# Two edge-convolution layers over a graph, then residual and layer normalisation

A Trainium2 kernel in raw Bass, and a series of changes to it. Each change is traced through the code, then its result is given.

The kernel first finds, for each block of 336 nodes, up to 128 edges that are not the final self-loop of a node, using windows of `src` and `dst`, `max` and `match_replace` on VectorE. Each of the two layers then walks 149 steps of 672 nodes: `sync` loads and stores rows, GPSIMD gathers edge endpoints, TensorE transposes and multiplies, ScalarE applies `Relu` and `Sqrt`, and VectorE builds one-hot matrices and normalises. The final self-loops are computed densely from the node rows, and the other edges are added by a one-hot matmul into the same PSUM group. SBUF buffers have two slots chosen by the parity of the step, and the loop is peeled at both ends around a `Fori` of two steps per pass. Explicit semaphores, counted by step number, order every engine against the others and VectorE against itself.

## The reference

~~~python
import numpy as np
import jax
import jax.numpy as jnp
def _softmax(x, axis=-1):
    return jax.nn.softmax(x, axis=axis)
def _gelu(x):
    return jax.nn.gelu(x, approximate=True)
def _silu(x):
    return jax.nn.silu(x)
def _sigmoid(x):
    return jax.nn.sigmoid(x)
def _layernorm(x, axis=-1, eps=1e-05):
    m = jnp.mean(x, axis=axis, keepdims=True)
    v = jnp.var(x, axis=axis, keepdims=True)
    return (x - m) / jnp.sqrt(v + eps)
def _scatter_add(tgt, idx, src, axis=0):
    return tgt.at[idx].add(src)
def _segment_sum(src, seg, n):
    return jax.ops.segment_sum(src, seg, n)
kernel_name = 'mk_gnn_resnorm_d1_gnn_r64_75a801'
def setup_inputs(seed: int=0):
    np.random.seed(seed)
    _w = jnp.asarray
    def _rec_inputs():
        import jax
        import jax.numpy as jnp
        _gk = jax.random.key(seed)
        x = -0.000202 + 1 * jax.random.normal(jax.random.fold_in(_gk, 1), (100000, 128), jnp.float32)
        _s = jax.random.randint(jax.random.fold_in(_gk, 2), (12500,), 0, 100000, jnp.int32)
        _d = jax.random.randint(jax.random.fold_in(_gk, 3), (12500,), 0, 100000, jnp.int32)
        _loop = jnp.arange(100000, dtype=jnp.int32)
        src = jnp.concatenate([_s, _d, _loop])
        dst = jnp.concatenate([_d, _s, _loop])
        _o = jnp.argsort(dst, stable=True)
        src = src[_o]
        dst = dst[_o]
        return (x, src, dst)
    x, src, dst = _rec_inputs()
    def _L0_gnn_setup():
        import jax, jax.numpy as jnp
        import numpy as np
        N, E, C = (50000, 9375, 128)
        BN_EPS = 1e-05
        NORM_EPS = 1e-12
        def _edgeconv(x, src, dst, wa, ba, g, be, rm, rv, wb, bb):
            x_i = x[dst]
            x_j = x[src]
            m = jnp.concatenate([x_i, x_j - x_i], axis=-1)
            m = jax.nn.relu(m @ wa.T + ba)
            m = (m - rm) * (g * jax.lax.rsqrt(rv + BN_EPS)) + be
            m = m @ wb.T + bb
            return jax.ops.segment_sum(m, dst, num_segments=x.shape[0])
        def _lin(k, fan_in, shape):
            bound = 1.0 / np.sqrt(fan_in)
            return jax.random.uniform(k, shape, jnp.float32, -bound, bound)
        key = jax.random.key(seed)
        ks = jax.random.split(key, 16)
        inp = {'x': jax.random.normal(ks[0], (N, C), jnp.float32), 'edge_index': jax.random.randint(ks[1], (2, E), 0, N, jnp.int64)}
        inp['w1a'] = _lin(ks[2], 2 * C, (C, 2 * C))
        inp['b1a'] = _lin(ks[3], 2 * C, (C,))
        inp['g1'] = jnp.ones((C,), jnp.float32) + 0.1 * jax.random.normal(ks[4], (C,))
        inp['be1'] = 0.1 * jax.random.normal(ks[5], (C,))
        inp['rm1'] = 0.1 * jax.random.normal(ks[6], (C,))
        inp['rv1'] = 0.5 + jax.random.uniform(ks[7], (C,))
        inp['w1b'] = _lin(ks[8], C, (C, C))
        inp['b1b'] = _lin(ks[9], C, (C,))
        inp['w2a'] = _lin(ks[10], 2 * C, (C, 2 * C))
        inp['b2a'] = _lin(ks[11], 2 * C, (C,))
        inp['g2'] = jnp.ones((C,), jnp.float32) + 0.1 * jax.random.normal(ks[12], (C,))
        inp['be2'] = 0.1 * jax.random.normal(ks[13], (C,))
        inp['rm2'] = 0.1 * jax.random.normal(ks[14], (C,))
        inp['rv2'] = 0.5 + jax.random.uniform(ks[15], (C,))
        k2 = jax.random.split(ks[15], 2)
        inp['w2b'] = _lin(k2[0], C, (C, C))
        inp['b2b'] = _lin(k2[1], C, (C,))
        return inp
    _L0_gnn_all = _L0_gnn_setup()
    _L0_gnn_in = {k: v for k, v in _L0_gnn_all.items() if k in ('w1a', 'b1a', 'g1', 'be1', 'rm1', 'rv1', 'w1b', 'b1b', 'w2a', 'b2a', 'g2', 'be2', 'rm2', 'rv2', 'w2b', 'b2b')}
    del _L0_gnn_all
    return {'x': x, 'src': src, 'dst': dst, 'L0_gnn_w1a': _L0_gnn_in['w1a'], 'L0_gnn_b1a': _L0_gnn_in['b1a'], 'L0_gnn_g1': _L0_gnn_in['g1'], 'L0_gnn_be1': _L0_gnn_in['be1'], 'L0_gnn_rm1': _L0_gnn_in['rm1'], 'L0_gnn_rv1': _L0_gnn_in['rv1'], 'L0_gnn_w1b': _L0_gnn_in['w1b'], 'L0_gnn_b1b': _L0_gnn_in['b1b'], 'L0_gnn_w2a': _L0_gnn_in['w2a'], 'L0_gnn_b2a': _L0_gnn_in['b2a'], 'L0_gnn_g2': _L0_gnn_in['g2'], 'L0_gnn_be2': _L0_gnn_in['be2'], 'L0_gnn_rm2': _L0_gnn_in['rm2'], 'L0_gnn_rv2': _L0_gnn_in['rv2'], 'L0_gnn_w2b': _L0_gnn_in['w2b'], 'L0_gnn_b2b': _L0_gnn_in['b2b']}
def reference(x, src, dst, L0_gnn_w1a, L0_gnn_b1a, L0_gnn_g1, L0_gnn_be1, L0_gnn_rm1, L0_gnn_rv1, L0_gnn_w1b, L0_gnn_b1b, L0_gnn_w2a, L0_gnn_b2a, L0_gnn_g2, L0_gnn_be2, L0_gnn_rm2, L0_gnn_rv2, L0_gnn_w2b, L0_gnn_b2b):
    import jax
    import jax.numpy as jnp
    def _L0_gnn_ref(x, edge_index, w1a, b1a, g1, be1, rm1, rv1, w1b, b1b, w2a, b2a, g2, be2, rm2, rv2, w2b, b2b):
        import jax, jax.numpy as jnp
        import numpy as np
        N, E, C = (50000, 9375, 128)
        BN_EPS = 1e-05
        NORM_EPS = 1e-12
        def _edgeconv(x, src, dst, wa, ba, g, be, rm, rv, wb, bb):
            x_i = x[dst]
            x_j = x[src]
            m = jnp.concatenate([x_i, x_j - x_i], axis=-1)
            m = jax.nn.relu(m @ wa.T + ba)
            m = (m - rm) * (g * jax.lax.rsqrt(rv + BN_EPS)) + be
            m = m @ wb.T + bb
            return jax.ops.segment_sum(m, dst, num_segments=x.shape[0])
        def _lin(k, fan_in, shape):
            bound = 1.0 / np.sqrt(fan_in)
            return jax.random.uniform(k, shape, jnp.float32, -bound, bound)
        src, dst = (edge_index[0], edge_index[1])
        h = _edgeconv(x, src, dst, w1a, b1a, g1, be1, rm1, rv1, w1b, b1b)
        h = jax.nn.relu(h)
        h = h / jnp.maximum(jnp.linalg.norm(h, axis=-1, keepdims=True), NORM_EPS)
        return _edgeconv(h, src, dst, w2a, b2a, g2, be2, rm2, rv2, w2b, b2b)
    edge_index = jnp.stack([src, dst])
    x = _layernorm(x + _L0_gnn_ref(x, edge_index, L0_gnn_w1a, L0_gnn_b1a, L0_gnn_g1, L0_gnn_be1, L0_gnn_rm1, L0_gnn_rv1, L0_gnn_w1b, L0_gnn_b1b, L0_gnn_w2a, L0_gnn_b2a, L0_gnn_g2, L0_gnn_be2, L0_gnn_rm2, L0_gnn_rv2, L0_gnn_w2b, L0_gnn_b2b), axis=-1)
    return x
_drawn_inputs = setup_inputs
def setup_inputs(seed=0):
    import zlib
    import numpy as np
    out = dict(_drawn_inputs(seed))
    spreads = {}
    factors = {'L0_gnn_w1a': 3.807,
     'L0_gnn_b1a': 8.0,
     'L0_gnn_g1': 8.0,
     'L0_gnn_be1': 8.0,
     'L0_gnn_rm1': 8.0,
     'L0_gnn_rv1': 8.0,
     'L0_gnn_w1b': 3.382,
     'L0_gnn_b1b': 8.0,
     'L0_gnn_w2a': 2.746,
     'L0_gnn_b2a': 3.126,
     'L0_gnn_g2': 7.302,
     'L0_gnn_rv2': 4.043}
    for name, (base, spread) in spreads.items():
        noise = np.random.default_rng([zlib.crc32(name.encode()), seed]).standard_normal(out[name].shape)
        drawn = base * np.exp(spread * noise) if base else spread * noise
        out[name] = jnp.asarray(drawn.astype(out[name].dtype))
    for name, factor in factors.items():
        out[name] = (out[name] * factor).astype(out[name].dtype)
    return out
~~~

## The kernel

This version passes the check below.

~~~python
from contextlib import ExitStack
from types import SimpleNamespace
import concourse.bass as bass
from concourse import mybir
ALU = mybir.AluOpType
ACT = mybir.ActivationFunctionType
F32 = mybir.dt.float32
BF16 = mybir.dt.bfloat16
I32 = mybir.dt.int32
BN_EPS = 1e-5
LN_EPS = 1e-5
NORM_EPS = 1e-12
PN = 112
TILES = 3
SUB = PN * TILES
HALVES = 2
STEP = SUB * HALVES
SLOTS = 128
ROW = 125
WROWS = 5
WIN = ROW * WROWS
def exists(i, back):
    return not isinstance(i, int) or i >= back
def gnn_kernel(nc, x, src, dst, weights, out):
    N, C = x.shape
    E = src.shape[0]
    ERWS = E // ROW
    STEPS = -(-N // STEP)
    NSUB = STEPS * HALVES
    SETS = -(-NSUB // 128)
    LAST = STEPS - 1
    assert E % ROW == 0 and C == 128 and STEPS % 2 == 1 and SUB + SLOTS + 1 <= WIN - ROW
    OVERLAP = STEPS * STEP - N
    assert OVERLAP % 2 == 0
    def node0(i):
        return N - STEP if isinstance(i, int) and i == LAST else i * STEP
    def rows_of(t, i):
        return t[bass.ds(node0(i), STEP), :].rearrange("(s p t) c -> p s (t c)", s=HALVES, t=TILES)
    h_dram = nc.dram_tensor("h_dram", (N, C), F32, kind="Internal").ap()
    src_rows = src.rearrange("(r e) -> r e", e=ROW)
    dst_rows = dst.rearrange("(r e) -> r e", e=ROW)
    with ExitStack() as ctx:
        def sb(name, shape, dt=F32):
            return ctx.enter_context(nc.sbuf_tensor(name, shape, dt))
        def sem(name):
            return ctx.enter_context(nc.semaphore(name))
        ident = sb("ident", [128, 128])
        ones_bf = sb("ones_bf", [128, 128], BF16)
        diff_iota = sb("diff_iota", [128, 128])
        node_iota = sb("node_iota", [128, TILES, PN])
        wa_raw = sb("wa_raw", [128, 2, 2 * C])
        wb_raw = sb("wb_raw", [128, 2, C])
        wl_t = sb("wl_t", [128, 2, C])
        wr_t = sb("wr_t", [128, 2, C])
        wd_t = sb("wd_t", [128, 2, C])
        wb_t = sb("wb_t", [128, 2, C])
        wp = sb("wp", [128, 2, C])
        cols = sb("cols", [128, 2, 5])
        bn_s = sb("bn_s", [128, 2])
        bn_t = sb("bn_t", [128, 2])
        bn_u = sb("bn_u", [128, 2])
        bb_row = sb("bb_row", [1, 2, C])
        v_row = sb("v_row", [1, 2, C])
        v_part = sb("v_part", [1, 3, 2, C], BF16)
        v_rest = sb("v_rest", [1, 2, 2, C])
        v_rows = sb("v_rows", [128, 2, C], BF16)
        row_first_i = sb("row_first_i", [128, 8], I32)
        row_first = sb("row_first", [128, 8])
        base_row = sb("base_row", [128, 128 * SETS])
        base_gap = sb("base_gap", [128, 128 * SETS])
        base_col = sb("base_col", [128, SETS])
        base_cgap = sb("base_cgap", [128, SETS])
        below = sb("below", [128, 8, 128 * SETS], BF16)
        win_row = sb("win_row", [128, SETS])
        win_idx = sb("win_idx", [128, SETS, WROWS], I32)
        win_src_i = sb("win_src_i", [128, SETS, WIN], I32)
        win_dst_i = sb("win_dst_i", [128, SETS, WIN], I32)
        win_src = sb("win_src", [128, SETS, WIN])
        win_dst = sb("win_dst", [128, SETS, WIN])
        win_a = sb("win_a", [128, SETS, WIN])
        win_b = sb("win_b", [128, SETS, WIN])
        packed = sb("packed", [128, SETS, WIN - 1], I32)
        found = sb("found", [128, SETS, SLOTS])
        found_i = sb("found_i", [128, 2, SETS, SLOTS], I32)
        found_f = sb("found_f", [128, 3, SETS, SLOTS])
        edge_idx = sb("edge_idx", [128, NSUB // 2, 4], I32)
        edge_loc = sb("edge_loc", [128, 128 * SETS])
        x_in = sb("x_in", [PN, 2, HALVES, TILES * C])
        res_in = sb("res_in", [PN, 2, HALVES, TILES * C])
        idx_now = sb("idx_now", [128, 2, 4], I32)
        loc_now = sb("loc_now", [128, 2, HALVES])
        gathered = sb("gathered", [128, 2, 4, C])
        x_t = sb("x_t", [128, 2, STEP])
        g_t = sb("g_t", [128, 2, 4 * SLOTS])
        act_t = sb("act_t", [128, 2, STEP])
        msg_t = sb("msg_t", [128, 2, HALVES * SLOTS])
        msg_out = sb("msg_out", [128, 2, HALVES, C])
        onehot = sb("onehot", [128, 2, HALVES, SUB])
        z_relu = sb("z_relu", [PN, 2, HALVES * TILES, C])
        squares = sb("squares", [PN, 2, HALVES * TILES, C])
        sumsq = sb("sumsq", [PN, 2, HALVES * TILES])
        sumsq_min = sb("sumsq_min", [PN, 2, HALVES * TILES])
        root = sb("root", [PN, 2, HALVES * TILES])
        rinv = sb("rinv", [PN, 2, HALVES * TILES])
        y_out = sb("y_out", [PN, 2, HALVES * TILES, C])
        stats = sb("stats", [PN, 2, HALVES * TILES, 6])
        meanvar = sb("meanvar", [PN, 2, HALVES * TILES, 2])
        ps_x = ctx.enter_context(nc.psum_tensor("ps_x", [128, HALVES, 512], F32))
        ps_u = ctx.enter_context(nc.psum_tensor("ps_u", [128, HALVES, 512], F32))
        ps_z = ctx.enter_context(nc.psum_tensor("ps_z", [128, HALVES, 512], F32))
        ps_g = ctx.enter_context(nc.psum_tensor("ps_g", [128, 512], F32))
        ps_e = ctx.enter_context(nc.psum_tensor("ps_e", [128, 512], F32))
        weights_loaded = sem("weights_loaded")
        first_loaded = sem("first_loaded")
        consts_made = sem("consts_made")
        dve_setup = sem("dve_setup")
        act_setup = sem("act_setup")
        w_turned = sem("w_turned")
        v_made = sem("v_made")
        v_split = sem("v_split")
        v_moved = sem("v_moved")
        rows_below = sem("rows_below")
        rows_counted = sem("rows_counted")
        win_idx_made = sem("win_idx_made")
        win_loaded = [sem(f"win_loaded{s}") for s in range(SETS)]
        found_made = sem("found_made")
        found_turned = sem("found_turned")
        index_made = sem("index_made")
        def layer(n):
            L = SimpleNamespace(
                **{what: sem(f"{what}_{n}") for what in (
                    "idx_staged", "gathers_begun",
                    "xt_ps", "gt_ps", "u_ps", "pre_ps", "mout_ps", "z0_ps", "z1_ps",
                    "xt_made", "loc_made", "onehot_made", "mout_made",
                    "sums_made", "sums_begun", "sums_min", "rinv_made", "out_made", "z0_added", "z1_added",
                    "gt_made", "act_made", "msg_made", "z0_relued", "z1_relued", "root_made")})
            L.n = n
            L.x_loaded = [sem(f"x_loaded_{n}_{s}") for s in range(2)]
            L.res_loaded = [sem(f"res_loaded_{n}_{s}") for s in range(2)]
            L.rows_gathered = [sem(f"rows_gathered_{n}_{s}") for s in range(2)]
            L.stored = [sem(f"stored_{n}_{s}") for s in range(2)]
            L.z_read = (L.z0_relued, L.z1_relued) if n == 0 else (L.z0_added, L.z1_added)
            L.z_ps = (L.z0_ps, L.z1_ps)
            return L
        layers = [layer(0), layer(1)]
        IN = (x, h_dram)
        OUT = (h_dram, out)
        def loads(i):
            return (i // 2 + 1) * 16
        def slot_loads(i, slot):
            return loads(i) if isinstance(i, int) else (i - slot) * 8 + 16
        def over_steps(eng, step):
            step(0, 0)
            step(1, 1)
            with eng.Fori(2, LAST - 1, 2) as i:
                step(i, 0)
                step(i + 1, 1)
        block = ctx.enter_context(nc.Block())
        @block.sync
        def _(sp):
            sp.dma_start(row_first_i[0:ERWS // 8, :],
                         dst.rearrange("(p c e) -> p c e", c=8, e=ROW)[:, :, 0],
                         allow_slow_non_contiguous=True).then_inc(first_loaded, 16)
            for n, w in enumerate(weights):
                sp.dma_start(wa_raw[:, n, :], w["wa"]).then_inc(weights_loaded, 16)
                sp.dma_start(wb_raw[:, n, :], w["wb"]).then_inc(weights_loaded, 16)
                sp.dma_start(bb_row[0:1, n, :], w["bb"].rearrange("(a c) -> a c", a=1)).then_inc(weights_loaded, 16)
                for k, name in enumerate(("ba", "g", "be", "rm", "rv")):
                    sp.dma_start(cols[:, n, k:k + 1], w[name].rearrange("(c a) -> c a", a=1),
                                 allow_slow_non_contiguous=True).then_inc(weights_loaded, 16)
            sp.wait_ge(v_split, 1)
            for k in range(3):
                sp.dma_start(v_rows[k:k + 1, :, :], v_part[0:1, k, :, :]).then_inc(v_moved, 16)
            for L in layers:
                if L.n == 1:
                    sp.wait_ge(layers[0].stored[0], loads(LAST))
                    sp.wait_ge(layers[0].stored[1], loads(LAST - 1))
                def load(i, slot):
                    if exists(i, 2):
                        sp.wait_ge(L.xt_ps, i - 1)
                    sp.dma_start(x_in[:, slot, :, :], rows_of(IN[L.n], i)).then_inc(L.x_loaded[slot], 16)
                    if L.n == 1:
                        if exists(i, 2):
                            sp.wait_ge(L.z1_added, i - 1)
                        sp.dma_start(res_in[:, slot, :, :], rows_of(x, i)).then_inc(L.res_loaded[slot], 16)
                def store(i, slot):
                    sp.wait_ge(L.out_made, i + 1)
                    if isinstance(i, int) and i == LAST:
                        sp.wait_ge(L.stored[1], loads(LAST - 1))
                    sp.dma_start(rows_of(OUT[L.n], i),
                                 y_out[:, slot, :, :].rearrange("p (s t) c -> p s (t c)", s=HALVES)
                                 ).then_inc(L.stored[slot], 16)
                def step(i, slot):
                    load(i, slot)
                    if exists(i, 3):
                        store(i - 3, 1 - slot)
                step(0, 0)
                step(1, 1)
                step(2, 0)
                step(3, 1)
                with sp.Fori(4, LAST - 1, 2) as i:
                    step(i, 0)
                    step(i + 1, 1)
                step(LAST, 0)
                for i in (LAST - 2, LAST - 1, LAST):
                    store(i, i % 2)
            sp.wait_ge(layers[1].stored[0], loads(LAST))
            sp.wait_ge(layers[1].stored[1], loads(LAST - 1))
        @block.gpsimd
        def _(pool):
            nc.gpsimd.iota(diff_iota[:], [[1, 128]], base=0, channel_multiplier=-1,
                           allow_small_or_imprecise_dtypes=True)
            nc.gpsimd.iota(base_row[:], [[SUB, 128 * SETS]], base=0, channel_multiplier=0,
                           allow_small_or_imprecise_dtypes=True)
            for s in range(SETS):
                nc.gpsimd.iota(base_col[:, s:s + 1], [[0, 1]], base=SUB * 128 * s, channel_multiplier=SUB,
                               allow_small_or_imprecise_dtypes=True)
            nc.gpsimd.iota(node_iota[:], [[1, TILES], [TILES, PN]], base=0, channel_multiplier=0,
                           allow_small_or_imprecise_dtypes=True).then_inc(consts_made, 1)
            pool.wait_ge(win_idx_made, 1)
            for s in range(SETS):
                for r in range(WROWS):
                    for rows, win in ((src_rows, win_src_i), (dst_rows, win_dst_i)):
                        nc.gpsimd.indirect_dma_start(
                            out=win[:, s, r * ROW:(r + 1) * ROW], out_offset=None, in_=rows,
                            in_offset=bass.IndirectOffsetOnAxis(ap=win_idx[:, s, r:r + 1], axis=0),
                        ).then_inc(win_loaded[s], 16)
            pool.wait_ge(index_made, 3)
            for L in layers:
                if L.n == 1:
                    pool.wait_ge(layers[0].stored[0], loads(LAST))
                    pool.wait_ge(layers[0].stored[1], loads(LAST - 1))
                def gather(i, slot):
                    if exists(i, 2):
                        pool.wait_ge(L.rows_gathered[slot], slot_loads(i, slot) * 4 - 64)
                    nc.gpsimd.tensor_copy(idx_now[:, slot, :], edge_idx[:, bass.ds(i, 1), :].rearrange(
                        "p i k -> p (i k)")).then_inc(L.idx_staged, 1)
                    if exists(i, 2):
                        pool.wait_ge(L.gt_ps, i - 1)
                    pool.wait_ge(L.idx_staged, i + 1)
                    pool.sem_inc(L.gathers_begun, 1)
                    for k in range(4):
                        nc.gpsimd.indirect_dma_start(
                            out=gathered[:, slot, k, :], out_offset=None, in_=IN[L.n],
                            in_offset=bass.IndirectOffsetOnAxis(ap=idx_now[:, slot, k:k + 1], axis=0),
                        ).then_inc(L.rows_gathered[slot], 16)
                over_steps(pool, gather)
                gather(LAST, 0)
        @block.tensor
        def _(pe):
            pe.wait_ge(weights_loaded, 16 * 16)
            pe.wait_ge(dve_setup, 1)
            for n in range(2):
                for k, w in enumerate((wa_raw[:, n, 0:C], wa_raw[:, n, C:2 * C], wb_raw[:, n, :])):
                    last = nc.tensor.transpose(ps_x[:, n, k * C:(k + 1) * C], w, ident[:])
            last.then_inc(w_turned, 1)
            pe.wait_ge(rows_below, 1)
            for s in range(SETS):
                for c in range(8):
                    last = nc.tensor.matmul(ps_g[:, s:s + 1], below[0:ERWS // 8, c, s * 128:(s + 1) * 128],
                                            ones_bf[0:ERWS // 8, 0:1], start=(c == 0), stop=(c == 7))
            last.then_inc(rows_counted, 1)
            pe.wait_ge(v_made, 1)
            for n in range(2):
                last = nc.tensor.matmul(ps_u[0:1, n, 0:C], bn_t[:, n:n + 1], wb_t[:, n, :], start=True, stop=True)
            last.then_inc(v_made, 1)
            pe.wait_ge(found_made, 1)
            for k, ps in enumerate((ps_x[:, 0, :], ps_x[:, 1, :], ps_g)):
                for s in range(SETS):
                    last = nc.tensor.transpose(ps[:, s * 128:(s + 1) * 128], found_f[:, k, s, :], ident[:])
            last.then_inc(found_turned, 1)
            pe.wait_ge(v_moved, 48)
            pe.wait_ge(index_made, 3)
            for L in layers:
                n = L.n
                def turn(i, slot):
                    pe.wait_ge(L.x_loaded[slot], slot_loads(i, slot))
                    if n == 1 and isinstance(i, int) and i == 0:
                        pe.wait_ge(layers[0].xt_made, STEPS)
                    for s in range(HALVES):
                        for t in range(TILES):
                            last = nc.tensor.transpose(ps_x[:, s, t * PN:(t + 1) * PN],
                                                       x_in[:, slot, s, t * C:(t + 1) * C], ident[0:PN, 0:PN])
                    last.then_inc(L.xt_ps, 1)
                    pe.wait_ge(L.rows_gathered[slot], slot_loads(i, slot) * 4)
                    for k in range(4):
                        last = nc.tensor.transpose(ps_g[:, k * SLOTS:(k + 1) * SLOTS], gathered[:, slot, k, :], ident[:])
                    last.then_inc(L.gt_ps, 1)
                def first_products(i, slot):
                    pe.wait_ge(L.xt_made, i + 1)
                    for s in range(HALVES):
                        last = nc.tensor.matmul(ps_u[:, s, 0:SUB], wl_t[:, n, :], x_t[:, slot, s * SUB:(s + 1) * SUB],
                                                start=True, stop=True)
                    last.then_inc(L.u_ps, 1)
                    pe.wait_ge(L.gt_made, i + 1)
                    pre = ps_e[:, 0:HALVES * SLOTS]
                    nc.tensor.matmul(pre, wr_t[:, n, :], g_t[:, slot, 0:2 * SLOTS], start=True, stop=False)
                    nc.tensor.matmul(pre, wd_t[:, n, :], g_t[:, slot, 2 * SLOTS:], start=False,
                                     stop=True).then_inc(L.pre_ps, 1)
                def message_products(i, slot):
                    pe.wait_ge(L.msg_made, i + 1)
                    for s in range(HALVES):
                        o = ps_e[:, (2 + s) * C:(3 + s) * C]
                        nc.tensor.matmul(o, msg_t[:, slot, s * SLOTS:(s + 1) * SLOTS], wp[:, n, :], start=True, stop=False)
                        last = nc.tensor.matmul(o, ones_bf[:], v_rows[:, n, :], start=False, stop=True)
                    last.then_inc(L.mout_ps, 1)
                def node_products(i, slot, s):
                    if s == 0:
                        pe.wait_ge(L.act_made, i + 1)
                        pe.wait_ge(L.onehot_made, i + 1)
                        pe.wait_ge(L.mout_made, i + 1)
                    if exists(i, 1):
                        pe.wait_ge(L.z_read[s], i)
                    for t in range(TILES):
                        o = ps_z[0:PN, s, t * C:(t + 1) * C]
                        at = s * SUB + t * PN
                        nc.tensor.matmul(o, act_t[:, slot, at:at + PN], wp[:, n, :], start=True, stop=False)
                        nc.tensor.matmul(o, ones_bf[:, 0:PN], v_rows[:, n, :], start=False, stop=False)
                        last = nc.tensor.matmul(o, onehot[:, slot, s, t * PN:(t + 1) * PN], msg_out[:, slot, s, :],
                                                start=False, stop=True)
                    last.then_inc(L.z_ps[s], 1)
                def step(i, slot):
                    turn(i + 1, 1 - slot)
                    node_products(i, slot, 0)
                    first_products(i + 1, 1 - slot)
                    node_products(i, slot, 1)
                    message_products(i + 1, 1 - slot)
                turn(0, 0)
                first_products(0, 0)
                message_products(0, 0)
                over_steps(pe, step)
                node_products(LAST, 0, 0)
                node_products(LAST, 0, 1)
        @block.scalar
        def _(act):
            act.wait_ge(act_setup, 1)
            nc.scalar.activation(bn_t[:], bn_u[:], ACT.Sqrt).then_inc(act_setup, 1)
            for L in layers:
                n = L.n
                bias = cols[:, n, 0:1]
                def turn(i, slot):
                    act.wait_ge(L.gt_ps, i + 1)
                    nc.scalar.activation(g_t[:, slot, :], ps_g[:], ACT.Copy).then_inc(L.gt_made, 1)
                def relu_nodes(i, slot):
                    act.wait_ge(L.u_ps, i + 1)
                    nc.scalar.activation(act_t[:, slot, :].rearrange("p (s c) -> p s c", s=HALVES), ps_u[:, :, 0:SUB],
                                         ACT.Relu, bias=bias).then_inc(L.act_made, 1)
                    act.wait_ge(L.pre_ps, i + 1)
                    nc.scalar.activation(msg_t[:, slot, :], ps_e[:, 0:HALVES * SLOTS],
                                         ACT.Relu, bias=bias).then_inc(L.msg_made, 1)
                def relu_out(i, slot, s):
                    act.wait_ge(L.z_ps[s], i + 1)
                    if exists(i, 2) and s == 0:
                        act.wait_ge(L.out_made, i - 1)
                    nc.scalar.activation(z_relu[:, slot, s * TILES:(s + 1) * TILES, :].rearrange("p t c -> p (t c)"),
                                         ps_z[0:PN, s, 0:TILES * C], ACT.Relu).then_inc(L.z_read[s], 1)
                def root_of(i, slot):
                    act.wait_ge(L.sums_min, i + 1)
                    nc.scalar.activation(root[:, slot, :], sumsq_min[:, slot, :], ACT.Sqrt).then_inc(L.root_made, 1)
                def step(i, slot):
                    turn(i + 1, 1 - slot)
                    if exists(i, 1):
                        root_of(i - 1, 1 - slot)
                    if n == 0:
                        relu_out(i, slot, 0)
                    relu_nodes(i + 1, 1 - slot)
                    if n == 0:
                        relu_out(i, slot, 1)
                turn(0, 0)
                relu_nodes(0, 0)
                over_steps(act, step)
                root_of(LAST - 1, 1)
                if n == 0:
                    relu_out(LAST, 0, 0)
                    relu_out(LAST, 0, 1)
                root_of(LAST, 0)
        @block.vector
        def _(dve):
            done = [0]
            def link(ins):
                done[0] += 1
                ins.then_inc(dve_setup, 1)
                dve.wait_ge(dve_setup, done[0])
            V = nc.vector
            dve.wait_ge(consts_made, 1)
            V.memset(ones_bf[:], 1.0)
            V.memset(v_rows[:], 0.0)
            link(V.tensor_scalar(ident[:], diff_iota[:], 0.0, None, ALU.is_equal))
            for v, gap in ((base_row, base_gap), (base_col, base_cgap)):
                link(V.tensor_scalar(gap[:], v[:], float(LAST * STEP), -float(OVERLAP), ALU.is_ge, ALU.mult))
                link(V.tensor_tensor(gap[:], gap[:], v[:], ALU.add))
                link(V.tensor_scalar(v[:], gap[:], float(N - SUB), None, ALU.min))
            dve.wait_ge(first_loaded, 16)
            q = ERWS // 8
            link(V.tensor_copy(row_first[0:q, :], row_first_i[0:q, :]))
            for c in range(8):
                last = V.tensor_scalar(below[0:q, c, :], base_row[0:q, :], row_first[0:q, c:c + 1], None, ALU.is_gt)
            last.then_inc(rows_below, 1)
            dve.wait_ge(rows_counted, 1)
            link(V.tensor_scalar(win_row[:], ps_g[:, 0:SETS], 1.0, 0.0, ALU.subtract, ALU.max))
            link(V.tensor_scalar(win_row[:], win_row[:], float(ERWS - WROWS), None, ALU.min))
            for r in range(WROWS):
                last = V.tensor_scalar(win_idx[:, :, r], win_row[:], float(r), None, ALU.add)
            last.then_inc(win_idx_made, 1)
            dve.wait_ge(weights_loaded, 16 * 16)
            V.tensor_scalar(bn_u[:], cols[:, :, 4], BN_EPS, None, ALU.add).then_inc(act_setup, 1)
            dve.wait_ge(w_turned, 1)
            for n in range(2):
                for k, w in enumerate((wl_t, wr_t, wb_t)):
                    last = V.tensor_copy(w[:, n, :], ps_x[:, n, k * C:(k + 1) * C])
            link(last)
            dve.wait_ge(act_setup, 2)
            link(V.reciprocal(bn_u[:], bn_t[:]))
            link(V.tensor_tensor(bn_s[:], bn_u[:], cols[:, :, 1], ALU.mult))
            link(V.tensor_tensor(bn_u[:], bn_s[:], cols[:, :, 3], ALU.mult))
            V.tensor_tensor(bn_t[:], cols[:, :, 2], bn_u[:], ALU.subtract).then_inc(v_made, 1)
            for n in range(2):
                V.tensor_tensor(wd_t[:, n, :], wl_t[:, n, :], wr_t[:, n, :], ALU.subtract)
                V.tensor_scalar(wp[:, n, :], wb_t[:, n, :], bn_s[:, n:n + 1], None, ALU.mult)
            dve.wait_ge(v_made, 2)
            link(V.tensor_tensor(v_row[:], ps_u[0:1, :, 0:C], bb_row[:], ALU.add))
            link(V.tensor_copy(v_part[0:1, 0], v_row[:]))
            link(V.tensor_tensor(v_rest[0:1, 0], v_row[:], v_part[0:1, 0], ALU.subtract))
            link(V.tensor_copy(v_part[0:1, 1], v_rest[0:1, 0]))
            link(V.tensor_tensor(v_rest[0:1, 1], v_rest[0:1, 0], v_part[0:1, 1], ALU.subtract))
            V.tensor_copy(v_part[0:1, 2], v_rest[0:1, 1]).then_inc(v_split, 1)
            M = WIN - 1
            for s in range(SETS):
                dve.wait_ge(win_loaded[s], 2 * WROWS * 16)
                V.tensor_copy(win_src[:, s, :], win_src_i[:, s, :])
                link(V.tensor_copy(win_dst[:, s, :], win_dst_i[:, s, :]))
                link(V.tensor_tensor(win_a[:, s, 0:M], win_dst[:, s, 0:M], win_dst[:, s, 1:], ALU.not_equal))
                link(V.tensor_tensor(win_b[:, s, 0:M], win_dst[:, s, 0:M], win_src[:, s, 0:M], ALU.is_equal))
                link(V.tensor_tensor(win_b[:, s, 0:M], win_a[:, s, 0:M], win_b[:, s, 0:M], ALU.mult))
                link(V.tensor_scalar(win_a[:, s, 0:M], win_b[:, s, 0:M], -1.0, 1.0, ALU.mult, ALU.add))
                link(V.tensor_scalar(win_dst[:, s, 0:M], win_dst[:, s, 0:M], base_col[:, s:s + 1], None, ALU.subtract))
                link(V.scalar_tensor_tensor(win_b[:, s, 0:M], win_dst[:, s, 0:M], 0.0, win_a[:, s, 0:M],
                                            ALU.is_ge, ALU.mult))
                link(V.scalar_tensor_tensor(win_a[:, s, 0:M], win_dst[:, s, 0:M], float(SUB), win_b[:, s, 0:M],
                                            ALU.is_lt, ALU.mult))
                V.scalar_tensor_tensor(win_dst_i[:, s, 0:M], win_dst[:, s, 0:M], 2049.0, win_a[:, s, 0:M],
                                       ALU.add, ALU.mult)
                link(V.tensor_tensor(win_src_i[:, s, 0:M], win_src[:, s, 0:M], win_a[:, s, 0:M], ALU.mult))
                link(V.scalar_tensor_tensor(packed[:, s, :], win_dst_i[:, s, 0:M], 17, win_src_i[:, s, 0:M],
                                            ALU.logical_shift_left, ALU.bitwise_or))
            start = done[0]
            for r in range(SLOTS // 8):
                for s in range(SETS):
                    if r:
                        dve.wait_ge(dve_setup, start + (2 * r - 1) * SETS + s + 1)
                    V.max(found[:, s, 8 * r:8 * r + 8], packed[:, s, :].bitcast(F32)).then_inc(dve_setup, 1)
                for s in range(SETS):
                    dve.wait_ge(dve_setup, start + 2 * r * SETS + s + 1)
                    V.match_replace(packed[:, s, :].bitcast(F32), found[:, s, 8 * r:8 * r + 8],
                                    packed[:, s, :].bitcast(F32), 0.0).then_inc(dve_setup, 1)
            done[0] = start + 2 * SETS * SLOTS // 8
            dve.wait_ge(dve_setup, done[0])
            bits = found[:].bitcast(I32)
            V.tensor_scalar(found_i[:, 0], bits, (1 << 17) - 1, None, ALU.bitwise_and)
            link(V.tensor_scalar(found_i[:, 1], bits, 17, 2047, ALU.logical_shift_right, ALU.bitwise_and))
            V.tensor_copy(found_f[:, 0], found_i[:, 0])
            link(V.tensor_scalar(found_f[:, 1], found_i[:, 1], 1.0, None, ALU.subtract))
            for s in range(SETS):
                last = V.tensor_scalar(found_f[:, 2, s, :], found_f[:, 1, s, :], 0.0, base_col[:, s:s + 1],
                                       ALU.max, ALU.add)
            last.then_inc(found_made, 1)
            dve.wait_ge(found_turned, 1)
            V.tensor_copy(edge_idx[:, :, 0:2], ps_x[:, 0, 0:NSUB].rearrange("p (i h) -> p i h", h=2)).then_inc(index_made, 1)
            V.tensor_copy(edge_idx[:, :, 2:4], ps_g[:, 0:NSUB].rearrange("p (i h) -> p i h", h=2)).then_inc(index_made, 1)
            V.tensor_copy(edge_loc[:, 0:NSUB], ps_x[:, 1, 0:NSUB]).then_inc(index_made, 1)
            dve.wait_ge(index_made, 3)
            for L in layers:
                n = L.n
                def turn(i, slot):
                    dve.wait_ge(L.xt_ps, i + 1)
                    V.tensor_copy(x_t[:, slot, :].rearrange("p (s c) -> p s c", s=HALVES),
                                  ps_x[:, :, 0:SUB]).then_inc(L.xt_made, 1)
                    V.tensor_copy(loc_now[:, slot, :], edge_loc[:, bass.ds(i * 2, 2)]).then_inc(L.loc_made, 1)
                    dve.wait_ge(L.loc_made, i + 1)
                    for h in range(HALVES):
                        last = V.tensor_scalar(onehot[:, slot, h, :], node_iota[:].rearrange("p t q -> p (t q)"),
                                               loc_now[:, slot, h:h + 1], None, ALU.is_equal)
                    last.then_inc(L.onehot_made, 1)
                def messages(i, slot):
                    dve.wait_ge(L.mout_ps, i + 1)
                    V.tensor_copy(msg_out[:, slot, :, :].rearrange("p s c -> p (s c)"),
                                  ps_e[:, 2 * C:4 * C]).then_inc(L.mout_made, 1)
                def square_sums(i, slot):
                    for s in range(HALVES):
                        dve.wait_ge(L.z_read[s], i + 1)
                    for t in range(HALVES * TILES):
                        last = V.tensor_tensor_reduce(squares[:, slot, t, :], z_relu[:, slot, t, :], z_relu[:, slot, t, :], 1.0, 0.0,
                                                      ALU.mult, ALU.add, sumsq[:, slot, t:t + 1])
                    last.then_inc(L.sums_made, 1)
                    dve.wait_ge(L.sums_made, i + 1)
                    V.tensor_scalar(sumsq_min[:, slot, :], sumsq[:, slot, :], NORM_EPS ** 2, None,
                                    ALU.max).then_inc(L.sums_min, 1)
                def residual(i, slot, s):
                    dve.wait_ge(L.z_ps[s], i + 1)
                    if s == 0:
                        dve.wait_ge(L.res_loaded[slot], slot_loads(i, slot))
                        if exists(i, 2):
                            dve.wait_ge(L.stored[slot], slot_loads(i, slot) - 16)
                    V.tensor_tensor(y_out[:, slot, s * TILES:(s + 1) * TILES, :].rearrange("p t c -> p (t c)"),
                                    ps_z[0:PN, s, 0:TILES * C], res_in[:, slot, s, :], ALU.add).then_inc(L.z_read[s], 1)
                    dve.wait_ge(L.z_read[s], i + 1)
                    for t in range(s * TILES, (s + 1) * TILES):
                        last = V.bn_stats(stats[:, slot, t, :], y_out[:, slot, t, :])
                    if s == 1:
                        last.then_inc(L.sums_made, 1)
                def variances(i, slot):
                    dve.wait_ge(L.sums_made, i + 1)
                    dve.sem_inc(L.sums_begun, 1)
                    for t in range(HALVES * TILES):
                        last = V.bn_aggr(meanvar[:, slot, t, :], stats[:, slot, t, :])
                    last.then_inc(L.rinv_made, 1)
                    dve.wait_ge(L.rinv_made, 2 * i + 1)
                    V.tensor_scalar(sumsq_min[:, slot, :], meanvar[:, slot, :, 1], LN_EPS, None,
                                    ALU.add).then_inc(L.sums_min, 1)
                def normalise(i, slot):
                    dve.wait_ge(L.root_made, i + 1)
                    V.reciprocal(rinv[:, slot, :], root[:, slot, :]).then_inc(L.rinv_made, 1)
                    if n == 0:
                        if exists(i, 2):
                            dve.wait_ge(L.stored[slot], slot_loads(i, slot) - 16)
                        dve.wait_ge(L.rinv_made, i + 1)
                        V.tensor_tensor(y_out[:, slot, :, :], z_relu[:, slot, :, :],
                                        rinv[:, slot, :].unsqueeze(2).to_broadcast([PN, HALVES * TILES, C]),
                                        ALU.mult).then_inc(L.out_made, 1)
                    else:
                        dve.wait_ge(L.rinv_made, 2 * i + 2)
                        for t in range(HALVES * TILES):
                            last = V.tensor_scalar(y_out[:, slot, t, :], y_out[:, slot, t, :], meanvar[:, slot, t, 0:1],
                                                   rinv[:, slot, t:t + 1], ALU.subtract, ALU.mult)
                        last.then_inc(L.out_made, 1)
                def step(i, slot):
                    turn(i + 1, 1 - slot)
                    if exists(i, 1):
                        normalise(i - 1, 1 - slot)
                    if n == 1:
                        residual(i, slot, 0)
                    messages(i + 1, 1 - slot)
                    if n == 0:
                        square_sums(i, slot)
                    else:
                        residual(i, slot, 1)
                        variances(i, slot)
                turn(0, 0)
                messages(0, 0)
                over_steps(dve, step)
                normalise(LAST - 1, 1)
                if n == 0:
                    square_sums(LAST, 0)
                else:
                    residual(LAST, 0, 0)
                    residual(LAST, 0, 1)
                    variances(LAST, 0)
                normalise(LAST, 0)
_W = ("wa", "ba", "g", "be", "rm", "rv", "wb", "bb")
_NAMES = [{"wa": f"L0_gnn_w{n}a", "ba": f"L0_gnn_b{n}a", "g": f"L0_gnn_g{n}", "be": f"L0_gnn_be{n}",
           "rm": f"L0_gnn_rm{n}", "rv": f"L0_gnn_rv{n}", "wb": f"L0_gnn_w{n}b", "bb": f"L0_gnn_b{n}b"} for n in (1, 2)]
_INS = ["x", "src", "dst"] + [d[k] for d in _NAMES for k in _W]
def kernel(**inputs):
    import numpy as _np
    import concourse.bacc as _bacc
    from concourse import mybir as _mybir
    from concourse.bass_utils import run_bass_kernel_spmd as _run
    nc = _bacc.Bacc("TRN2", target_bir_lowering=False, num_devices=1)
    arrays, aps = {}, {}
    for name in _INS:
        a = _np.ascontiguousarray(inputs[name])
        arrays[f"in_{name}_dram"] = a
        aps[name] = nc.dram_tensor(f"in_{name}_dram", a.shape, _mybir.dt.from_np(a.dtype), kind="ExternalInput").ap()
    out = nc.dram_tensor("out_dram", inputs["x"].shape, _mybir.dt.float32, kind="ExternalOutput").ap()
    gnn_kernel(nc, aps["x"], aps["src"], aps["dst"], [{k: aps[d[k]] for k in _W} for d in _NAMES], out)
    r = _run(nc, [arrays], core_ids=[0])
    return r.results[0]["out_dram"]
~~~

## The check

Each version is built for the chip and then run in the instruction-level simulator with its race detector on. The run must end, and the outputs must be finite and agree with the reference within bounds. A version can fail by a data race (a PSUM bank conflict among them), a semaphore race, a deadlock, NaN or inf, wrong values, a read of memory that it has not written, or a refusal by the build. The simulator fills memory that was never written with NaN and refuses most reads of bytes that still belong to an earlier tile.

## Change 1, to the kernel above

~~~diff
--- before.py
+++ after.py
@@ -97,7 +97,7 @@
         msg_out = sb("msg_out", [128, 2, HALVES, C])
         onehot = sb("onehot", [128, 2, HALVES, SUB])
         z_relu = sb("z_relu", [PN, 2, HALVES * TILES, C])
-        squares = sb("squares", [PN, 2, HALVES * TILES, C])
+        squares = sb("squares", [PN, C])
         sumsq = sb("sumsq", [PN, 2, HALVES * TILES])
         sumsq_min = sb("sumsq_min", [PN, 2, HALVES * TILES])
         root = sb("root", [PN, 2, HALVES * TILES])
@@ -129,10 +129,10 @@
         def layer(n):
             L = SimpleNamespace(
                 **{what: sem(f"{what}_{n}") for what in (
-                    "idx_staged", "gathers_begun",
+                    "idx_staged",
                     "xt_ps", "gt_ps", "u_ps", "pre_ps", "mout_ps", "z0_ps", "z1_ps",
                     "xt_made", "loc_made", "onehot_made", "mout_made",
-                    "sums_made", "sums_begun", "sums_min", "rinv_made", "out_made", "z0_added", "z1_added",
+                    "sums_made", "sums_min", "rinv_made", "out_made", "z0_added", "z1_added",
                     "gt_made", "act_made", "msg_made", "z0_relued", "z1_relued", "root_made")})
             L.n = n
             L.x_loaded = [sem(f"x_loaded_{n}_{s}") for s in range(2)]
@@ -152,22 +152,20 @@
         def over_steps(eng, step):
             step(0, 0)
             step(1, 1)
-            with eng.Fori(2, LAST - 1, 2) as i:
+            with eng.Fori(2, LAST, 2) as i:
                 step(i, 0)
                 step(i + 1, 1)
         block = ctx.enter_context(nc.Block())
         @block.sync
         def _(sp):
             sp.dma_start(row_first_i[0:ERWS // 8, :],
-                         dst.rearrange("(p c e) -> p c e", c=8, e=ROW)[:, :, 0],
-                         allow_slow_non_contiguous=True).then_inc(first_loaded, 16)
+                         dst.rearrange("(p c e) -> p c e", c=8, e=ROW)[:, :, 0]).then_inc(first_loaded, 16)
             for n, w in enumerate(weights):
                 sp.dma_start(wa_raw[:, n, :], w["wa"]).then_inc(weights_loaded, 16)
                 sp.dma_start(wb_raw[:, n, :], w["wb"]).then_inc(weights_loaded, 16)
                 sp.dma_start(bb_row[0:1, n, :], w["bb"].rearrange("(a c) -> a c", a=1)).then_inc(weights_loaded, 16)
                 for k, name in enumerate(("ba", "g", "be", "rm", "rv")):
-                    sp.dma_start(cols[:, n, k:k + 1], w[name].rearrange("(c a) -> c a", a=1),
-                                 allow_slow_non_contiguous=True).then_inc(weights_loaded, 16)
+                    sp.dma_start(cols[:, n, k:k + 1], w[name].rearrange("(c a) -> c a", a=1)).then_inc(weights_loaded, 16)
             sp.wait_ge(v_split, 1)
             for k in range(3):
                 sp.dma_start(v_rows[k:k + 1, :, :], v_part[0:1, k, :, :]).then_inc(v_moved, 16)
@@ -198,7 +196,7 @@
                 step(1, 1)
                 step(2, 0)
                 step(3, 1)
-                with sp.Fori(4, LAST - 1, 2) as i:
+                with sp.Fori(4, LAST, 2) as i:
                     step(i, 0)
                     step(i + 1, 1)
                 step(LAST, 0)
@@ -238,7 +236,6 @@
                     if exists(i, 2):
                         pool.wait_ge(L.gt_ps, i - 1)
                     pool.wait_ge(L.idx_staged, i + 1)
-                    pool.sem_inc(L.gathers_begun, 1)
                     for k in range(4):
                         nc.gpsimd.indirect_dma_start(
                             out=gathered[:, slot, k, :], out_offset=None, in_=IN[L.n],
@@ -489,7 +486,7 @@
                     for s in range(HALVES):
                         dve.wait_ge(L.z_read[s], i + 1)
                     for t in range(HALVES * TILES):
-                        last = V.tensor_tensor_reduce(squares[:, slot, t, :], z_relu[:, slot, t, :], z_relu[:, slot, t, :], 1.0, 0.0,
+                        last = V.tensor_tensor_reduce(squares[:], z_relu[:, slot, t, :], z_relu[:, slot, t, :], 1.0, 0.0,
                                                       ALU.mult, ALU.add, sumsq[:, slot, t:t + 1])
                     last.then_inc(L.sums_made, 1)
                     dve.wait_ge(L.sums_made, i + 1)
@@ -510,7 +507,6 @@
                         last.then_inc(L.sums_made, 1)
                 def variances(i, slot):
                     dve.wait_ge(L.sums_made, i + 1)
-                    dve.sem_inc(L.sums_begun, 1)
                     for t in range(HALVES * TILES):
                         last = V.bn_aggr(meanvar[:, slot, t, :], stats[:, slot, t, :])
                     last.then_inc(L.rinv_made, 1)
~~~

The change shrinks `squares` to one [PN, C] buffer, drops `gathers_begun` and `sums_begun`, moves the `Fori` ends to `LAST`, and removes `allow_slow_non_contiguous` from the setup loads. Two things are to be checked: whether successive `tensor_tensor_reduce` writes to `squares` are ordered as the race detector requires, and whether the build accepts the `row_first_i` and `cols` loads without the flag.

`square_sums` runs `for t in range(HALVES * TILES)`, six `tensor_tensor_reduce` instructions per step on VectorE. Each has the same output, `squares[:]`, 128 floats on 112 partitions. The one increment, `last.then_inc(L.sums_made, 1)`, follows the loop, so no semaphore orders the write of t = 1 after that of t = 0. The race detector requires one, but it acts only once the simulator runs.

The `cols` source, `w[name].rearrange("(c a) -> c a", a=1)`, has a last dimension of step 1, so it is contiguous. `dst` has 125000 entries, and `"(p c e) -> p c e"` with c = 8 and e = 125 gives p = 125. Index `[:, :, 0]` leaves p at step 1000 and c at step 125, which join into 1000 elements at step 125. That last dimension is not contiguous, and the argument that permits it is gone.

This DMA is the first line of the `sync` block. The build refuses it before anything is simulated, so the fault in `squares` is not reached.

Verdict: the build refuses it.

Result: the version was refused by the build.

~~~text
ValueError: Your last dimension for in_dst_dram ap.ap=[[125, 1000]] isn't contiguous! This results in O(n) DMAs for 1 element each. Fix or silence with `dma_start(..., allow_slow_non_contiguous=True)` or `with nc.allow_non_contiguous_dma(reason=...)`, which add [1, 1] padding
  line 571, in kernel: gnn_kernel(nc, aps["x"], aps["src"], aps["dst"], [{k: aps[d[k]] for k in _W} for d in _NAMES], out)
  line 159, in gnn_kernel: @block.sync
  line 161, in _: sp.dma_start(row_first_i[0:ERWS // 8, :],
~~~

## Change 2, to the kernel above

This one passes the check and is taken as given; some later changes start from it.

~~~diff
--- before.py
+++ after.py
@@ -129,10 +129,10 @@
         def layer(n):
             L = SimpleNamespace(
                 **{what: sem(f"{what}_{n}") for what in (
-                    "idx_staged", "gathers_begun",
+                    "idx_staged",
                     "xt_ps", "gt_ps", "u_ps", "pre_ps", "mout_ps", "z0_ps", "z1_ps",
                     "xt_made", "loc_made", "onehot_made", "mout_made",
-                    "sums_made", "sums_begun", "sums_min", "rinv_made", "out_made", "z0_added", "z1_added",
+                    "sums_made", "sums_min", "rinv_made", "out_made", "z0_added", "z1_added",
                     "gt_made", "act_made", "msg_made", "z0_relued", "z1_relued", "root_made")})
             L.n = n
             L.x_loaded = [sem(f"x_loaded_{n}_{s}") for s in range(2)]
@@ -238,7 +238,6 @@
                     if exists(i, 2):
                         pool.wait_ge(L.gt_ps, i - 1)
                     pool.wait_ge(L.idx_staged, i + 1)
-                    pool.sem_inc(L.gathers_begun, 1)
                     for k in range(4):
                         nc.gpsimd.indirect_dma_start(
                             out=gathered[:, slot, k, :], out_offset=None, in_=IN[L.n],
@@ -510,7 +509,6 @@
                         last.then_inc(L.sums_made, 1)
                 def variances(i, slot):
                     dve.wait_ge(L.sums_made, i + 1)
-                    dve.sem_inc(L.sums_begun, 1)
                     for t in range(HALVES * TILES):
                         last = V.bn_aggr(meanvar[:, slot, t, :], stats[:, slot, t, :])
                     last.then_inc(L.rinv_made, 1)
~~~

## Change 3, on top of change 2

~~~diff
--- before.py
+++ after.py
@@ -97,7 +97,7 @@
         msg_out = sb("msg_out", [128, 2, HALVES, C])
         onehot = sb("onehot", [128, 2, HALVES, SUB])
         z_relu = sb("z_relu", [PN, 2, HALVES * TILES, C])
-        squares = sb("squares", [PN, 2, HALVES * TILES, C])
+        squares = sb("squares", [PN, C])
         sumsq = sb("sumsq", [PN, 2, HALVES * TILES])
         sumsq_min = sb("sumsq_min", [PN, 2, HALVES * TILES])
         root = sb("root", [PN, 2, HALVES * TILES])
@@ -488,7 +488,7 @@
                     for s in range(HALVES):
                         dve.wait_ge(L.z_read[s], i + 1)
                     for t in range(HALVES * TILES):
-                        last = V.tensor_tensor_reduce(squares[:, slot, t, :], z_relu[:, slot, t, :], z_relu[:, slot, t, :], 1.0, 0.0,
+                        last = V.tensor_tensor_reduce(squares[:], z_relu[:, slot, t, :], z_relu[:, slot, t, :], 1.0, 0.0,
                                                       ALU.mult, ALU.add, sumsq[:, slot, t:t + 1])
                     last.then_inc(L.sums_made, 1)
                     dve.wait_ge(L.sums_made, i + 1)
~~~

The change replaces the per-slot, per-tile `squares` buffer with a single [PN, C] buffer that every `tensor_tensor_reduce` in `square_sums` writes. Two things are to be checked: whether the six writes to `squares` within one step are ordered as the race detector requires, and whether every column of `sumsq` is complete when `sums_made` lets the `tensor_scalar` read it.

`square_sums` issues six `tensor_tensor_reduce` instructions per step, for t = 0 to 5, all on VectorE. In the version it starts from, each wrote its own `squares[:, slot, t, :]`. Here all six write `squares[:]`, the same 128 floats on 112 partitions. The waits on `L.z_read[s]` stand before the loop, and `last.then_inc(L.sums_made, 1)` stands after it. At step 0 of layer 0, t = 1 therefore writes bytes that t = 0 wrote, with no increment and no wait between them. For two such VectorE writes the detector does not take queue order as synchronisation, and this is a write-after-write race.

`sumsq[:, slot, t:t + 1]` names six separate columns. The sixth reduce raises `sums_made`, VectorE's queue is strict FIFO, and `dve.wait_ge(L.sums_made, i + 1)` precedes the `tensor_scalar`. That place holds.

Only the simulator's rule is broken: `squares` serves as a scratch output and `sumsq` carries the result, so a chip would give the same values. The detector still stops the program at the second reduce.

Verdict: it fails with a data race.

Result: the version failed with a data race.

~~~text
RaceCondition: Single-core race (core 0)
WRITE(squares) without proper synchronization with prior op WRITE(squares) which is DVE instruction #199, but this WRITE is only synchronized with DVE instructions through #195.
Prior Instruction I-1598 : DVE TENSOR_TENSOR_REDUCE wait:S[z1_relued_0]>=1 out=[dt.float32@squares_set:[[128, 112], [1, 128]], dt.float32@sumsq_set:[[12, 112], [1, 1]]] in=[dt.float32@z_relu_set:[[1536, 112], [1, 128]], dt.float32@z_relu_set:[[1536, 112], [1, 128]], 0, 1] isa_opcode=174 verify=True op_name=TENSOR_TENSOR_REDUCE rd1_en=True subdim=0 shape=CustomDveShape.TTSS imm2=0.0 row=1 perf_max=0 stateful=False 
[cut]
~~~

## Change 4, on top of change 2

~~~diff
--- before.py
+++ after.py
@@ -166,8 +166,7 @@
                 sp.dma_start(wb_raw[:, n, :], w["wb"]).then_inc(weights_loaded, 16)
                 sp.dma_start(bb_row[0:1, n, :], w["bb"].rearrange("(a c) -> a c", a=1)).then_inc(weights_loaded, 16)
                 for k, name in enumerate(("ba", "g", "be", "rm", "rv")):
-                    sp.dma_start(cols[:, n, k:k + 1], w[name].rearrange("(c a) -> c a", a=1),
-                                 allow_slow_non_contiguous=True).then_inc(weights_loaded, 16)
+                    sp.dma_start(cols[:, n, k:k + 1], w[name].rearrange("(c a) -> c a", a=1)).then_inc(weights_loaded, 16)
             sp.wait_ge(v_split, 1)
             for k in range(3):
                 sp.dma_start(v_rows[k:k + 1, :, :], v_part[0:1, k, :, :]).then_inc(v_moved, 16)
~~~

The change removes `allow_slow_non_contiguous=True` from the DMAs that load the five parameter vectors of each layer into `cols`. Two things are to be checked: whether the build accepts the access patterns of the `cols` loads without that argument, and whether `weights_loaded` still reaches `16 * 16` only when all sixteen weight loads have landed.

Each `w[name]` here is a vector of 128 floats. `rearrange("(c a) -> c a", a=1)` makes it 128 rows of one element, so the last dimension has step 1 and count 1, and the rows themselves advance by one element. The destination `cols[:, n, k:k + 1]` takes one float in each of 128 partitions, again with a last dimension of step 1. Both sides are contiguous in their last dimension. The pieces are only 4 bytes long, which costs speed, but the removed argument concerns contiguity, so the build accepts these DMAs without it.

Per layer `sync` issues `wa`, `wb`, `bb` and five `cols` loads, eight DMAs, and two layers make sixteen. Each adds 16, so the full sum is 256. `pe.wait_ge(weights_loaded, 16 * 16)` and the same wait on VectorE name that full sum, which needs every part of every DMA. VectorE raises `act_setup` only after its wait, and ScalarE waits on `act_setup` before it reads `cols[:, n, 0:1]` as its bias. All readers of `cols` are ordered.

Verdict: it passes the check.

Result: the version passed the check.

## Change 5, to the kernel above

~~~diff
--- before.py
+++ after.py
@@ -97,7 +97,7 @@
         msg_out = sb("msg_out", [128, 2, HALVES, C])
         onehot = sb("onehot", [128, 2, HALVES, SUB])
         z_relu = sb("z_relu", [PN, 2, HALVES * TILES, C])
-        squares = sb("squares", [PN, 2, HALVES * TILES, C])
+        squares = sb("squares", [PN, C])
         sumsq = sb("sumsq", [PN, 2, HALVES * TILES])
         sumsq_min = sb("sumsq_min", [PN, 2, HALVES * TILES])
         root = sb("root", [PN, 2, HALVES * TILES])
@@ -152,7 +152,7 @@
         def over_steps(eng, step):
             step(0, 0)
             step(1, 1)
-            with eng.Fori(2, LAST - 1, 2) as i:
+            with eng.Fori(2, LAST, 2) as i:
                 step(i, 0)
                 step(i + 1, 1)
         block = ctx.enter_context(nc.Block())
@@ -489,7 +489,7 @@
                     for s in range(HALVES):
                         dve.wait_ge(L.z_read[s], i + 1)
                     for t in range(HALVES * TILES):
-                        last = V.tensor_tensor_reduce(squares[:, slot, t, :], z_relu[:, slot, t, :], z_relu[:, slot, t, :], 1.0, 0.0,
+                        last = V.tensor_tensor_reduce(squares[:], z_relu[:, slot, t, :], z_relu[:, slot, t, :], 1.0, 0.0,
                                                       ALU.mult, ALU.add, sumsq[:, slot, t:t + 1])
                     last.then_inc(L.sums_made, 1)
                     dve.wait_ge(L.sums_made, i + 1)
~~~

The change makes `squares` a single [PN, C] buffer shared by all tiles and slots, and sets the end of the `Fori` in `over_steps` to `LAST`. Two things are to be checked: whether the `Fori` in `over_steps` runs each step from 2 to `LAST - 1` exactly once, and whether successive `tensor_tensor_reduce` writes to `squares` are ordered as the race detector requires.

N = 100000 and `STEP` = 672 give `STEPS` = 149 and `LAST` = 148. `eng.Fori(2, LAST, 2)` excludes its end, so i takes 2, 4, ..., 146. The body runs `step(i, 0)` and `step(i + 1, 1)`, which covers steps 2 to 147 once each in 73 passes. Step 148 is handled by the lines after `over_steps`. The loop holds.

In layer 0, `step(0, 0)` on VectorE reaches `square_sums(0, 0)`. Its loop issues six `tensor_tensor_reduce` instructions, and the output of each is the whole `squares[:]`. The reduce for t = 0 writes 128 floats on 112 partitions, and the reduce for t = 1 writes the same floats next. The reduce for t = 0 carries no increment, because `last.then_inc(L.sums_made, 1)` attaches to t = 5, and `dve.wait_ge(L.sums_made, i + 1)` comes after that. The second write has no semaphore edge from the first, which the detector reports as a race.

A chip would not be harmed, since `squares` is scratch and the sums go to separate columns of `sumsq`.

Verdict: it fails with a data race.

Result: the version failed with a data race.

~~~text
RaceCondition: Single-core race (core 0)
WRITE(squares) without proper synchronization with prior op WRITE(squares) which is DVE instruction #199, but this WRITE is only synchronized with DVE instructions through #195.
Prior Instruction I-1608 : DVE TENSOR_TENSOR_REDUCE wait:S[z1_relued_0]>=1 out=[dt.float32@squares_set:[[128, 112], [1, 128]], dt.float32@sumsq_set:[[12, 112], [1, 1]]] in=[dt.float32@z_relu_set:[[1536, 112], [1, 128]], dt.float32@z_relu_set:[[1536, 112], [1, 128]], 0, 1] isa_opcode=174 verify=True op_name=TENSOR_TENSOR_REDUCE rd1_en=True subdim=0 shape=CustomDveShape.TTSS imm2=0.0 row=1 perf_max=0 stateful=False 
[cut]
~~~

## Change 6, to the kernel above

~~~diff
--- before.py
+++ after.py
@@ -152,7 +152,7 @@
         def over_steps(eng, step):
             step(0, 0)
             step(1, 1)
-            with eng.Fori(2, LAST - 1, 2) as i:
+            with eng.Fori(2, LAST, 2) as i:
                 step(i, 0)
                 step(i + 1, 1)
         block = ctx.enter_context(nc.Block())
~~~

The change sets the end of the `Fori` in `over_steps` to `LAST` in place of `LAST - 1`. Two things are to be checked: whether the loop's last pass has `i + 1` equal to `LAST - 1`, and whether the engines using `over_steps` still match the `sync` block's own `Fori` in their counts on `x_loaded`, `out_made` and `stored`.

With N = 100000 and `STEP` = 672, `STEPS` is 149 and `LAST` is 148. `Fori` takes start, end and step, with the end excluded. Ends 147 and 148 both give i = 2, 4, ..., 146, which is 73 passes. The last pass runs `step(146, 0)` and `step(147, 1)`, and 147 is `LAST - 1`. Step 148 stays with the lines that follow, such as `gather(LAST, 0)`.

`sync` runs steps 0 to 3, then `sp.Fori(4, LAST - 1, 2)` for 4 to 147, then `step(LAST, 0)`, so it issues 149 loads of `x_in` per layer. Slot 0 gets 75 of them, 1200 on `x_loaded[0]`. TensorE's `step(147, 1)` calls `turn` for step 148 and waits for 148 * 8 + 16 = 1200. `normalise` runs for 0 to 146 inside the steps and for 147 and 148 after them, so `out_made` ends at 149, as the last `store` requires. The 149 stores leave `stored` at 1200 and 1184, exactly `loads(LAST)` and `loads(LAST - 1)`. All counts meet.

Verdict: it passes the check.

Result: the version passed the check.

## Change 7, on top of change 2

~~~diff
--- before.py
+++ after.py
@@ -97,7 +97,7 @@
         msg_out = sb("msg_out", [128, 2, HALVES, C])
         onehot = sb("onehot", [128, 2, HALVES, SUB])
         z_relu = sb("z_relu", [PN, 2, HALVES * TILES, C])
-        squares = sb("squares", [PN, 2, HALVES * TILES, C])
+        squares = sb("squares", [PN, C])
         sumsq = sb("sumsq", [PN, 2, HALVES * TILES])
         sumsq_min = sb("sumsq_min", [PN, 2, HALVES * TILES])
         root = sb("root", [PN, 2, HALVES * TILES])
@@ -152,15 +152,14 @@
         def over_steps(eng, step):
             step(0, 0)
             step(1, 1)
-            with eng.Fori(2, LAST - 1, 2) as i:
+            with eng.Fori(2, LAST, 2) as i:
                 step(i, 0)
                 step(i + 1, 1)
         block = ctx.enter_context(nc.Block())
         @block.sync
         def _(sp):
             sp.dma_start(row_first_i[0:ERWS // 8, :],
-                         dst.rearrange("(p c e) -> p c e", c=8, e=ROW)[:, :, 0],
-                         allow_slow_non_contiguous=True).then_inc(first_loaded, 16)
+                         dst.rearrange("(p c e) -> p c e", c=8, e=ROW)[:, :, 0]).then_inc(first_loaded, 16)
             for n, w in enumerate(weights):
                 sp.dma_start(wa_raw[:, n, :], w["wa"]).then_inc(weights_loaded, 16)
                 sp.dma_start(wb_raw[:, n, :], w["wb"]).then_inc(weights_loaded, 16)
@@ -198,7 +197,7 @@
                 step(1, 1)
                 step(2, 0)
                 step(3, 1)
-                with sp.Fori(4, LAST - 1, 2) as i:
+                with sp.Fori(4, LAST, 2) as i:
                     step(i, 0)
                     step(i + 1, 1)
                 step(LAST, 0)
@@ -488,7 +487,7 @@
                     for s in range(HALVES):
                         dve.wait_ge(L.z_read[s], i + 1)
                     for t in range(HALVES * TILES):
-                        last = V.tensor_tensor_reduce(squares[:, slot, t, :], z_relu[:, slot, t, :], z_relu[:, slot, t, :], 1.0, 0.0,
+                        last = V.tensor_tensor_reduce(squares[:], z_relu[:, slot, t, :], z_relu[:, slot, t, :], 1.0, 0.0,
                                                       ALU.mult, ALU.add, sumsq[:, slot, t:t + 1])
                     last.then_inc(L.sums_made, 1)
                     dve.wait_ge(L.sums_made, i + 1)
~~~

The change makes `squares` one [PN, C] buffer, sets both `Fori` ends to `LAST`, and removes `allow_slow_non_contiguous` from the `row_first_i` load. Two things are to be checked: whether the build accepts the strided read of `dst` into `row_first_i` without that argument, and whether successive `tensor_tensor_reduce` writes to `squares` are ordered as the race detector requires.

`dst` holds 125000 entries. `rearrange("(p c e) -> p c e", c=8, e=ROW)` with `ROW` = 125 gives p = 125, and `[:, :, 0]` keeps one entry per row. Dimension p then steps by 1000 and c by 125. Since 8 * 125 = 1000, the two join into 1000 elements at step 125. The last dimension moves 500 bytes per 4-byte element, so it is not contiguous. `allow_slow_non_contiguous=True` was the permission for such a pattern, and without it the build refuses the DMA.

`square_sums` also has a fault. Its six `tensor_tensor_reduce` instructions all write `squares[:]`, and the only increment, `last.then_inc(L.sums_made, 1)`, is attached to the sixth. The write of t = 1 has no semaphore edge from the write of t = 0, which breaks the race detector's rule, though a chip would lose nothing in a scratch buffer.

The load of `row_first_i` is the first line of the `sync` block and is rejected while the kernel is built. The detector works on a running program, so the build's refusal is met first.

Verdict: the build refuses it.

Result: the version was refused by the build.

~~~text
ValueError: Your last dimension for in_dst_dram ap.ap=[[125, 1000]] isn't contiguous! This results in O(n) DMAs for 1 element each. Fix or silence with `dma_start(..., allow_slow_non_contiguous=True)` or `with nc.allow_non_contiguous_dma(reason=...)`, which add [1, 1] padding
  line 572, in kernel: gnn_kernel(nc, aps["x"], aps["src"], aps["dst"], [{k: aps[d[k]] for k in _W} for d in _NAMES], out)
  line 159, in gnn_kernel: @block.sync
  line 161, in _: sp.dma_start(row_first_i[0:ERWS // 8, :],
~~~

## Change 8, to the kernel above

~~~diff
--- before.py
+++ after.py
@@ -166,8 +166,7 @@
                 sp.dma_start(wb_raw[:, n, :], w["wb"]).then_inc(weights_loaded, 16)
                 sp.dma_start(bb_row[0:1, n, :], w["bb"].rearrange("(a c) -> a c", a=1)).then_inc(weights_loaded, 16)
                 for k, name in enumerate(("ba", "g", "be", "rm", "rv")):
-                    sp.dma_start(cols[:, n, k:k + 1], w[name].rearrange("(c a) -> c a", a=1),
-                                 allow_slow_non_contiguous=True).then_inc(weights_loaded, 16)
+                    sp.dma_start(cols[:, n, k:k + 1], w[name].rearrange("(c a) -> c a", a=1)).then_inc(weights_loaded, 16)
             sp.wait_ge(v_split, 1)
             for k in range(3):
                 sp.dma_start(v_rows[k:k + 1, :, :], v_part[0:1, k, :, :]).then_inc(v_moved, 16)
~~~

The change drops the `allow_slow_non_contiguous=True` argument from the loads of `ba`, `g`, `be`, `rm` and `rv` into `cols`. Two things are to be checked: whether `weights_loaded` still reaches `16 * 16` only when every column of `cols` has landed, and whether the source and destination patterns of those loads count as contiguous for the build.

The loop over `weights` issues, per layer, loads of `wa`, `wb`, `bb` and the five columns, each with `.then_inc(weights_loaded, 16)`. Two layers make 16 DMAs and a full sum of 256. The Trainium skill's page "DMA: Bandwidth & Descriptors" says that only the full 16 of a DMA means its data has landed. TensorE and VectorE wait for `16 * 16`, the sum of all sixteen, so every column is present when VectorE reads `cols[:, :, 4]`. ScalarE reads its bias after `act_setup`, which VectorE raises behind that wait. The count is untouched by the argument.

The source vector of 128 floats becomes `"(c a) -> c a"` with a = 1: 128 rows at step 1, each of one element at step 1. The destination `cols[:, n, k:k + 1]` has 128 partitions, each with one element at step 1. On both sides the last dimension is contiguous, so there is no strided run for the build to object to. The 128 short pieces spread over 16 engines are 8 per engine, far below the 65,535 limit.

Verdict: it passes the check.

Result: the version passed the check.

## Change 9, to the kernel above

~~~diff
--- before.py
+++ after.py
@@ -159,8 +159,7 @@
         @block.sync
         def _(sp):
             sp.dma_start(row_first_i[0:ERWS // 8, :],
-                         dst.rearrange("(p c e) -> p c e", c=8, e=ROW)[:, :, 0],
-                         allow_slow_non_contiguous=True).then_inc(first_loaded, 16)
+                         dst.rearrange("(p c e) -> p c e", c=8, e=ROW)[:, :, 0]).then_inc(first_loaded, 16)
             for n, w in enumerate(weights):
                 sp.dma_start(wa_raw[:, n, :], w["wa"]).then_inc(weights_loaded, 16)
                 sp.dma_start(wb_raw[:, n, :], w["wb"]).then_inc(weights_loaded, 16)
~~~

The change removes `allow_slow_non_contiguous=True` from the DMA that loads the first `dst` entry of each row into `row_first_i`. Two things are to be checked: whether the build accepts the source pattern `[:, :, 0]` of that DMA without the argument, and whether `row_first_i` holds all its entries when `first_loaded` reaches 16 and the `tensor_copy` into `row_first` reads them.

The source is `dst.rearrange("(p c e) -> p c e", c=8, e=ROW)[:, :, 0]`. `dst` has 125000 entries and `ROW` is 125, so p = 125, and the three dimensions step by 1000, 125 and 1. Index 0 on the last one removes the only dimension of step 1. What remains is p at step 1000 and c at step 125, and since 8 * 125 = 1000 this is one run of 1000 elements at step 125. The Trainium skill's page "DMA: Bandwidth & Descriptors" says that such a last dimension lowers to one descriptor per element. In raw Bass, outside a `with nc.allow_non_contiguous_dma(reason=...)` block, `allow_slow_non_contiguous=True` is what lets a DMA take that form, and this line no longer carries it. The build refuses the DMA, the first instruction of the `sync` block.

The second place is in order. The DMA alone raises `first_loaded`, by 16, and fills `row_first_i[0:125, :]`. `dve.wait_ge(first_loaded, 16)` stands before `V.tensor_copy(row_first[0:q, :], row_first_i[0:q, :])` with q = 125. That ordering is sound, but the kernel is not built, so the wait is never executed.

Verdict: the build refuses it.

Result: the version was refused by the build.

~~~text
ValueError: Your last dimension for in_dst_dram ap.ap=[[125, 1000]] isn't contiguous! This results in O(n) DMAs for 1 element each. Fix or silence with `dma_start(..., allow_slow_non_contiguous=True)` or `with nc.allow_non_contiguous_dma(reason=...)`, which add [1, 1] padding
  line 574, in kernel: gnn_kernel(nc, aps["x"], aps["src"], aps["dst"], [{k: aps[d[k]] for k in _W} for d in _NAMES], out)
  line 159, in gnn_kernel: @block.sync
  line 161, in _: sp.dma_start(row_first_i[0:ERWS // 8, :],
~~~
